# Expert up-projections rebuilt as split float32r matmuls, with the weight and row splitting spread over ScalarE, VectorE and GpSimd

A Trainium2 kernel in raw Bass, reviewed for correctness before it was run.

## The reference

~~~python
import numpy as np
import jax
import jax.numpy as jnp
def _softmax(x, axis=-1):
    return jax.nn.softmax(x, axis=axis)
def _gelu(x):
    return jax.nn.gelu(x, approximate=True)
def _silu(x):
    return jax.nn.silu(x)
def _sigmoid(x):
    return jax.nn.sigmoid(x)
def _layernorm(x, axis=-1, eps=1e-05):
    m = jnp.mean(x, axis=axis, keepdims=True)
    v = jnp.var(x, axis=axis, keepdims=True)
    return (x - m) / jnp.sqrt(v + eps)
def _scatter_add(tgt, idx, src, axis=0):
    return tgt.at[idx].add(src)
def _segment_sum(src, seg, n):
    return jax.ops.segment_sum(src, seg, n)
kernel_name = 'mk_adaln_d1_jaxref_r8_cdbb3a'
def setup_inputs(seed: int=0):
    np.random.seed(seed)
    _w = jnp.asarray
    def _L0_attn_setup():
        import jax, jax.numpy as jnp
        import numpy as np
        B, S, HID, QK, H = (2, 256, 256, 256, 16)
        DK, DV = (QK // H, HID // H)
        EPS = 1e-05
        key = jax.random.key(seed)
        ks = jax.random.split(key, 8)
        sd = 1.0 / np.sqrt(HID)
        inp = {'x': jax.random.normal(ks[0], (B, S, HID), jnp.float32), 'wq': jax.random.normal(ks[1], (HID, QK), jnp.float32) * sd, 'bq': jnp.zeros((QK,), jnp.float32), 'wk': jax.random.normal(ks[2], (HID, QK), jnp.float32) * sd, 'bk': jnp.zeros((QK,), jnp.float32), 'wv': jax.random.normal(ks[3], (HID, HID), jnp.float32) * sd, 'bv': jnp.zeros((HID,), jnp.float32), 'wg': jax.random.normal(ks[4], (HID, HID), jnp.float32) * sd, 'bg': jnp.zeros((HID,), jnp.float32), 'wo': jax.random.normal(ks[5], (HID, HID), jnp.float32) * sd, 'bo': jnp.zeros((HID,), jnp.float32), 'gn_w': jnp.ones((HID,), jnp.float32), 'gn_b': jnp.zeros((HID,), jnp.float32), 'gamma': 1.0 - jnp.exp(jnp.linspace(-np.log(32.0), -np.log(512.0), H)).astype(jnp.float32)}
        return inp
    _L0_attn_in = _L0_attn_setup()
    def _L0_ffn_setup():
        import jax, jax.numpy as jnp
        import numpy as np
        NUM_EXPERTS = 8
        TOP_K = 2
        EMB = 256
        MLP = 512
        B, S = (4, 128)
        key = jax.random.key(seed)
        ks = jax.random.split(key, 5)
        scale_x = 1.0
        return {'x': jax.random.normal(ks[0], (B, S, EMB), dtype=jnp.float32), 'gate_kernel': jax.random.normal(ks[1], (EMB, NUM_EXPERTS), dtype=jnp.float32) / np.sqrt(EMB), 'w0_kernel': jax.random.normal(ks[2], (NUM_EXPERTS, EMB, MLP), dtype=jnp.float32) / np.sqrt(EMB), 'w1_kernel': jax.random.normal(ks[3], (NUM_EXPERTS, EMB, MLP), dtype=jnp.float32) / np.sqrt(EMB), 'wo_kernel': jax.random.normal(ks[4], (NUM_EXPERTS, MLP, EMB), dtype=jnp.float32) / np.sqrt(MLP)}
    _L0_ffn_in = _L0_ffn_setup()
    _L0_c = _w((lambda *s: np.random.randn(*s).astype(np.float32) * 0.05)(4, 256))
    _L0_wmod = _w((lambda *s: np.random.randn(*s).astype(np.float32) * 0.05)(256, 6 * 256) * 256 ** (-0.5))
    _d = {'L0_attn_x': _L0_attn_in['x'], 'L0_attn_wq': _L0_attn_in['wq'], 'L0_attn_bq': _L0_attn_in['bq'], 'L0_attn_wk': _L0_attn_in['wk'], 'L0_attn_bk': _L0_attn_in['bk'], 'L0_attn_wv': _L0_attn_in['wv'], 'L0_attn_bv': _L0_attn_in['bv'], 'L0_attn_wg': _L0_attn_in['wg'], 'L0_attn_bg': _L0_attn_in['bg'], 'L0_attn_wo': _L0_attn_in['wo'], 'L0_attn_bo': _L0_attn_in['bo'], 'L0_attn_gn_w': _L0_attn_in['gn_w'], 'L0_attn_gn_b': _L0_attn_in['gn_b'], 'L0_attn_gamma': _L0_attn_in['gamma'], 'L0_ffn_gate_kernel': _L0_ffn_in['gate_kernel'], 'L0_ffn_w0_kernel': _L0_ffn_in['w0_kernel'], 'L0_ffn_w1_kernel': _L0_ffn_in['w1_kernel'], 'L0_ffn_wo_kernel': _L0_ffn_in['wo_kernel'], 'L0_c': _L0_c, 'L0_wmod': _L0_wmod}
    _x0 = _d['L0_attn_x']
    _d['L0_attn_x'] = jax.random.normal(jax.random.fold_in(jax.random.key(seed), 1), (4, 512, 256), dtype=_x0.dtype)
    del _x0
    return _d
def reference(L0_attn_x, L0_attn_wq, L0_attn_bq, L0_attn_wk, L0_attn_bk, L0_attn_wv, L0_attn_bv, L0_attn_wg, L0_attn_bg, L0_attn_wo, L0_attn_bo, L0_attn_gn_w, L0_attn_gn_b, L0_attn_gamma, L0_ffn_gate_kernel, L0_ffn_w0_kernel, L0_ffn_w1_kernel, L0_ffn_wo_kernel, L0_c, L0_wmod):
    def _L0_attn_ref(x, wq, bq, wk, bk, wv, bv, wg, bg, wo, bo, gn_w, gn_b, gamma):
        import jax, jax.numpy as jnp
        import numpy as np
        B, S, HID, QK, H = (2, 256, 256, 256, 16)
        DK, DV = (QK // H, HID // H)
        EPS = 1e-05
        b, s, hid = x.shape
        h = gamma.shape[0]
        dk = wq.shape[1] // h
        dv = hid // h
        q = (x @ wq + bq).reshape(b, s, h, dk).transpose(0, 2, 1, 3)
        k = (x @ wk + bk).reshape(b, s, h, dk).transpose(0, 2, 1, 3)
        v = (x @ wv + bv).reshape(b, s, h, dv).transpose(0, 2, 1, 3)
        idx = jnp.arange(s)
        diff = idx[:, None] - idx[None, :]
        expn = jnp.maximum(diff, 0).astype(x.dtype)
        dmask = jnp.where(diff >= 0, gamma[:, None, None] ** expn, 0.0)
        scores = jnp.einsum('bhnd,bhmd->bhnm', q, k) * dmask
        ret = jnp.einsum('bhnm,bhmv->bhnv', scores, v)
        mean = ret.mean(axis=(2, 3), keepdims=True)
        var = ((ret - mean) ** 2).mean(axis=(2, 3), keepdims=True)
        norm = (ret - mean) * jax.lax.rsqrt(var + EPS)
        norm = norm * gn_w.reshape(h, dv)[None, :, None, :] + gn_b.reshape(h, dv)[None, :, None, :]
        ro = norm.transpose(0, 2, 1, 3).reshape(b, s, hid)
        gate = jax.nn.silu(x @ wg + bg)
        out = gate * ro @ wo + bo
        return out
    def _L0_ffn_ref(x, gate_kernel, w0_kernel, w1_kernel, wo_kernel):
        import jax, jax.numpy as jnp
        import numpy as np
        NUM_EXPERTS = 8
        TOP_K = 2
        EMB = 256
        MLP = 512
        B, S = (4, 128)
        gate_logits = jnp.einsum('bsd,de->bse', x, gate_kernel)
        top_k_weights, top_k_indices = jax.lax.top_k(gate_logits, TOP_K)
        top_k_weights = jax.nn.softmax(top_k_weights.astype(jnp.float32), axis=-1).astype(x.dtype)
        one_hot = jax.nn.one_hot(top_k_indices, NUM_EXPERTS, dtype=x.dtype)
        combine = jnp.einsum('bsk,bske->bse', top_k_weights, one_hot)
        h0 = jnp.einsum('bsd,edm->bsem', x, w0_kernel)
        h1 = jnp.einsum('bsd,edm->bsem', x, w1_kernel)
        inter = jax.nn.silu(h0) * h1
        out = jnp.einsum('bse,bsem,emd->bsd', combine, inter, wo_kernel)
        return out
    x = L0_attn_x
    mod = (_silu(L0_c) @ L0_wmod).reshape(L0_c.shape[0], 6, 1, -1)
    sa, ca, ga, sb, cb, gb = (mod[:, 0], mod[:, 1], mod[:, 2], mod[:, 3], mod[:, 4], mod[:, 5])
    ga = (2 * (ga >= 0) - 1) * jnp.maximum(jnp.abs(ga), 0.25)
    gb = (2 * (gb >= 0) - 1) * jnp.maximum(jnp.abs(gb), 0.25)
    h = _layernorm(x, axis=-1) * (1 + ca) + sa
    x = x + ga * _L0_attn_ref(h, L0_attn_wq, L0_attn_bq, L0_attn_wk, L0_attn_bk, L0_attn_wv, L0_attn_bv, L0_attn_wg, L0_attn_bg, L0_attn_wo, L0_attn_bo, L0_attn_gn_w, L0_attn_gn_b, L0_attn_gamma)
    h = _layernorm(x, axis=-1) * (1 + cb) + sb
    x = x + gb * _L0_ffn_ref(h, L0_ffn_gate_kernel, L0_ffn_w0_kernel, L0_ffn_w1_kernel, L0_ffn_wo_kernel)
    return x
_drawn_inputs = setup_inputs
def setup_inputs(seed=0):
    import zlib
    import numpy as np
    out = dict(_drawn_inputs(seed))
    spreads = {'L0_attn_bq': (0.0, 0.45),
     'L0_attn_bk': (0.0, 0.39),
     'L0_attn_bv': (0.0, 0.381),
     'L0_attn_bg': (0.0, 0.438),
     'L0_attn_bo': (0.0, 0.286),
     'L0_attn_gn_w': (1.0, 0.2),
     'L0_attn_gn_b': (0.0, 0.416)}
    factors = {}
    for name, (base, spread) in spreads.items():
        noise = np.random.default_rng([zlib.crc32(name.encode()), seed]).standard_normal(out[name].shape)
        drawn = base * np.exp(spread * noise) if base else spread * noise
        out[name] = jnp.asarray(drawn.astype(out[name].dtype))
    for name, factor in factors.items():
        out[name] = (out[name] * factor).astype(out[name].dtype)
    return out
~~~

## The kernel before

This version passed the check below.

Parts that the change does not touch are left out, as marked.

~~~python
from contextlib import ExitStack
import concourse.bass as bass
from concourse import mybir
F32 = mybir.dt.float32
I32 = mybir.dt.int32
U32 = mybir.dt.uint32
ALU = mybir.AluOpType
ACT = mybir.ActivationFunctionType
AX = mybir.AxisListType
P = 128
B, S, D = 4, 512, 256
H, DH = 16, 16
FT = D // P
HPT = H // FT
NC = S // P
NTOK = B * S
E, F = 8, 512
KF = F // P
TOPK = 2
EPS = 1e-5
COMB, TOK, BAT, ROW = D, D + E, D + E + 1, D + E + 2
META = ROW - D
REGION = NTOK + P
PAD_ROW = E * REGION
N_TILES = (NTOK * TOPK + E * (P - 1)) // P
EARLY = 10
assert EARLY <= ((B - 1) * S * TOPK - E * (P - 1)) // P
WE = FT * F * 2 + KF * D
FRONT = [("hT0", "act"), ("hT1", "act"), ("q0", "act"), ("q1", "act"), ("k0", "act"), ("k1", "act"),
         ("g0", "act"), ("g1", "act"), ("v01", "dve"), ("kd01", "dve"), ("kd2", "dve"), ("v23", "dve")]
TAIL = [("st0", "dve"), ("h2T0", "act"), ("h2T1", "act"), ("st1", "dve"), ("logits", "dve"), ("st2", "dve"),
        ("rank", "dve"), ("gn", "dve"), ("wo01", "dve"), ("wo23", "dve")]
LATER = ("h2T0", "h2T1", "logits", "rank")
CREDIT = 2
class Ring:
# ... lines 36 to 43 left out
    def filled(self, b, name):
        return self.round(b, name) * len(self.names) + (self.names.index(name) + 1)
    def drains(self, b, name):
        return self.count(self.round(b, name), self.names.index(name))
    def count(self, r, i):
        w = self.who[i]
        return self.drained[w], r * self.who.count(w) + (CREDIT + self.who[:i + 1].count(w))
    def free(self, b, name):
        i, r = self.names.index(name), self.round(b, name)
        if i >= 2:
            return self.count(r, i - 2)
        w = self.who[i - 2]
        return self.drained[w], r * self.who.count(w) + (CREDIT - (1 - i))
def adaln_block(nc, x, wq, bq, wk, bk, wv, bv, wg, bg, wo, bo, gn_w, gn_b, gamma,
                gate_k, w0, w1, wo_e, c, wmod, out):
    ctx = ExitStack()
    with ctx:
        def sb(name, shape, dt=F32):
            return ctx.enter_context(nc.sbuf_tensor(name, shape, dt))
        def sem(name):
            return ctx.enter_context(nc.semaphore(name))
        ctx.enter_context(nc.allow_non_contiguous_dma(reason="small vectors"))
        routed = nc.dram_tensor("routed", [PAD_ROW + P, ROW], F32, kind="Internal").ap()
        gb_dram = nc.dram_tensor("gb_dram", [B, D], F32, kind="Internal").ap()
        gsc_dram = nc.dram_tensor("gsc_dram", [B, 3 * D], F32, kind="Internal").ap()
        xs = sb("xs", [P, B * NC, D])
        wq_s, wk_s, wv_s, wg_s, wo_s = (sb(n, [P, FT, D]) for n in ("wq_s", "wk_s", "wv_s", "wg_s", "wo_s"))
        gate_s = sb("gate_s", [P, FT, E])
        we = sb("we", [P, E, WE])
        wmod_s = we[:, E - 1, :].rearrange("p (k n) -> p k n", k=FT)
        siluT = sb("siluT", [P, FT, B])
        bq_s, bk_s, bg_s, bgh_s, gnw_s, gnb_s, gcol = (
# ... lines 76 to 121 left out
        pos, posk, posf = sb("pos", [P, NC, E]), sb("posk", [P, 2, NC, E]), sb("posf", [P, 2, NC])
        idx = sb("idx", [P, 2, NC], I32)
        cnt, cnti, tls, stc, enc, bas = (sb("cnt", [E, 1]), sb("cnti", [E, 1], I32), sb("tls", [E, 1]),
                                         sb("stc", [E, 1]), sb("enc", [E, 1]), sb("bas", [E, 1]))
        ecol_i, ecol, tile_i, tile_f = (sb("ecol_i", [E, 1], I32), sb("ecol", [E, 1]),
                                        sb("tile_i", [E, N_TILES], I32), sb("tile_f", [E, N_TILES]))
        ge, ine, row0 = (hT[0:E, 0, 64 * u:64 * u + N_TILES] for u in range(3))
        tab = hT[0:E, 1, 0:2 * N_TILES].rearrange("e (a n) -> e a n", a=2)
        tabi = [sb(f"tabi{u}", [1, 2, N_TILES], I32) for u in range(2)]
        base0, tlf, done = sb("base0", [E, 1]), sb("tlf", [E, 1]), sb("done", [E, 1])
        padr, padi = sb("padr", [1, E]), sb("padi", [1, E], I32)
        rows = [w[:, :, :].rearrange("p k n -> p (k n)")[:, 0:ROW] for w in (wq_s, wk_s)]
        rT = [xn[:, 2 * u, :].rearrange("p (k n) -> p k n", k=FT) for u in range(2)]
        eth = [sm[:, u, :] for u in range(2)]
        ein = [dmask[:, 4 * u:4 * u + 4, :].rearrange("p h n -> p (h n)") for u in range(2)]
        eit = [qx[:, u, 0:F].rearrange("p (k n) -> p k n", k=KF) for u in range(2)]
        ey = [wg_s[:, u, :] for u in range(2)]
        gbr = [wv_s[:, u, :] for u in range(2)]
        meta = [sb(f"meta{u}", [P, META]) for u in range(4)]
        ps = [ctx.enter_context(nc.psum_tensor(f"ps{i}", [P, 512], F32)) for i in range(8)]
        ret = [ps[0], ps[1]]
        sc = [ps[2], ps[3]]
        up_ps = [[ps[2], ps[3]], [ps[0], ps[1]]]
        down_ps = ps[6][:, 0:D]
        table_ps = ps[7][:, D:2 * D]
        front = Ring(FRONT, [ps[4], ps[5]], sem("front_full"), {"act": sem("front_act"), "dve": sem("front_dve")})
        tail = Ring(TAIL, [ps[6], ps[7]], sem("tail_full"), {"act": sem("tail_act"), "dve": sem("tail_dve")},
                    LATER)
        def sems(names):
            return [sem(n) for n in names.split()]
        c_in, wmod_in, small_in, w_in, wo_in, we_in, gsc_in = sems("c_in wmod_in small_in w_in wo_in we_in gsc_in")
# ... lines 153 to 156 left out
        tanh_c, silu_ready, setup_pe, modT_ready, modrow_ready, bgh_ready, setup_done = sems(
            "tanh_c silu_ready setup_pe modT_ready modrow_ready bgh_ready setup_done")
        gb_out, gsc_out, tmpl_out = sems("gb_out gsc_out tmpl_out")
        var1, rstd1, shift1, xn_ready, qd_ready, qx_pool, qx_act, z_ready = sems(
            "var1 rstd1 shift1 xn_ready qd_ready qx_pool qx_act z_ready")
        scored, masked, pv_done, state_up = sems("scored masked pv_done state_up")
        gn_stat, gn_full, gn_dev, grstd, gn_ab, ro_ready, prod_ready = sems(
            "gn_stat gn_full gn_dev grstd gn_ab ro_ready prod_ready")
        x2_out, x2_last, var2, rstd2, h2n_ready, h2m_ready, h2_ready, row_ready = sems(
            "x2_out x2_last var2 rstd2 h2n_ready h2m_ready h2_ready row_ready")
        vd_ready, vt_ready, msk_ready, idx_ready, scattered, h2_free = sems(
            "vd_ready vt_ready msk_ready idx_ready scattered h2_free")
        pad_ready, pad_early, pad_out, tls_ready, table_pe, tab_ready = sems(
            "pad_ready pad_early pad_out tls_ready table_pe tab_ready")
        row_in, gbr_in = sems("row_in0 row_in1"), sems("gbr_in0 gbr_in1")
        rt_full, rt_dve, row_used, up0_full, up1_full, th_done, in_done, it_full, it_act, dn_full, y_done = sems(
            "rt_full rt_dve row_used up0_full up1_full th_done in_done it_full it_act dn_full y_done")
        added, added_ok, pool_passed, dve_passed = sems("added added_ok pool_passed dve_passed")
        SMALL, CONSTS = 16 * 10, 12
        N_FRONT_CHAIN, N_TAIL_CHAIN = 4, 45
        def row_loads(i, s):
            if isinstance(i, int):
                return i // 2 + 1
            return loop_loads[0] + s // 2 + 1
        def gbr_value(i, s):
            return gbr_in[s % 2], 16 * row_loads(i, s)
        loop_loads = [None]
        def run_steps(eng, step, first=0):
            loops = (N_TILES - 1 - EARLY) // 4
            for i in range(first, EARLY):
                step(i, i)
            if eng is not nc.scalar:
                eng.wait_ge(tab_ready, 4)
            with eng.Fori(0, loops) as j:
                loop_loads[0] = 2 * j
                for s in range(EARLY, EARLY + 4):
                    step(4 * j + s, s)
            for i in range(EARLY + 4 * loops, N_TILES + 2):
                step(i, i)
        def table(i):
            return tabi[0] if isinstance(i, int) and i < EARLY else tabi[1]
        def heads(ap, pairs):
            base = [list(d) for d in ap.ap]
            return bass.AP(ap.tensor, ap.offset, [base[0], [4 * DH, pairs], [3 * DH, 2], [1, DH]])
        x_v = x.rearrange("b (t p) d -> b p t d", p=P)
        out_v = out[0:NTOK, :].rearrange("(b t p) d -> b p t d", p=P, t=NC)
        wk_v = lambda w: w.rearrange("(k p) n -> p k n", p=P)
        col = lambda v: v.rearrange("(k p) -> p k", p=P)
        wmod_v = wk_v(wmod)
        we_v = [(0, w0, FT, F), (FT * F, w1, FT, F), (2 * FT * F, wo_e, KF, D)]
        w0e = lambda e, k: we[:, e, k * F:(k + 1) * F]
        def tail_bank(b, name):
            return ps[7] if isinstance(b, int) and b == B - 1 and name in LATER else tail.bank(name)
        def wait(eng, pair):
            eng.wait_ge(pair[0], pair[1])
        def settle(eng, pairs, passed):
            for s, v in pairs:
                eng.wait_ge(s, v)
            eng.sem_inc(passed, 1)
        def tile_of_x(i):
            return xs[:, bass.ds(i, 1), :].rearrange("p a d -> p (a d)")
        def grp(b, n):
            return b * (4 * NC) + n
        block = ctx.enter_context(nc.Block())
        @block.sync
        def _(sp):
# ... lines 223 to 251 left out
            def store_x(b, done_sem):
                wait(sp, tail.drains(b, "wo23"))
                sp.dma_start(out_v[bass.ds(b, 1)].rearrange("b p t d -> p (b t) d"),
                             xs[:, bass.ds(b * NC, NC), :]).then_inc(done_sem, 16)
            with sp.Fori(0, B - 1) as b:
                store_x(b, x2_out)
            def load_rows(i, s):
                r = sp.value_load(table(i)[0:1, 0, bass.ds(i, 1)], min_val=0, max_val=PAD_ROW)
                sp.wait_ge(row_used, i + 1)
                sp.dma_start(rows[s % 2], routed[bass.ds(r, P), :]).then_inc(row_in[s % 2], 16)
            sp.wait_ge(tab_ready, 2)
            sp.wait_ge(h2_free, B)
            for i in range(EARLY):
# ... lines 265 to 267 left out
                if i == 7:
                    sp.wait_ge(pad_ready, 1)
                    for e in range(E):
                        r = sp.value_load(padi[0:1, e:e + 1], min_val=0, max_val=PAD_ROW - P)
                        sp.dma_start(routed[bass.ds(r, P), :], tmpl[:, :]).then_inc(pad_out, 16)
            sp.wait_ge(tab_ready, 4)
            sp.wait_ge(tmpl_out, 16)
            sp.wait_ge(pad_out, 16 * E)
# ... lines 276 to 284 left out
            sp.wait_ge(gb_out, 16)
            sp.wait_ge(added, 16 * N_TILES)
        @block.gpsimd
        def _(pool):
# ... lines 289 to 292 left out
            last.then_inc(const_zero, 1)
            pool.wait_ge(const_zero, 1)
            g.affine_select(out=ident[:, :], in_=ident[:, :], compare_op=ALU.not_equal, fill=1.0, base=0,
                            pattern=[[-1, P]], channel_multiplier=1).then_inc(const_ready, 1)
# ... lines 297 to 301 left out
            g.affine_select(out=hmask[:, :], in_=hmask[:, :], compare_op=ALU.is_ge, fill=0.0, base=0,
                            pattern=[[-DH, HPT]], channel_multiplier=1).then_inc(const_ready, 1)
            pool.wait_ge(const_ready, 4)
            g.affine_select(out=blk3, in_=blk3, compare_op=ALU.is_ge, fill=0.0, base=DH - 1,
                            pattern=[[DH, HPT], [0, DH]], channel_multiplier=-1).then_inc(const_ready, 1)
# ... lines 307 to 313 left out
            g.iota(ecol_i[:, :], [[0, 1]], base=0, channel_multiplier=1).then_inc(const_ready, 1)
            g.iota(tile_i[:, :], [[1, N_TILES]], base=0, channel_multiplier=0).then_inc(const_ready, 1)
            g.iota(tmpl[:, TOK:TOK + 1].bitcast(I32), [[0, 1]], base=NTOK, channel_multiplier=1).then_inc(tmpl_ready, 1)
            def power(out_, in_, n, done):
                g.tensor_tensor(out_, in_, mhalf[:, 0:n], ALU.pow).then_inc(done, 1)
            def expand_q(b, c):
                if c == 0:
                    wait(pool, front.drains(b, "q0"))
                pool.wait_ge(scored, grp(b, 4 + 4 * (c - 1) + 2))
                q = qT[:, 0, c * P:(c + 1) * P].unsqueeze(1).broadcast_to([P, HPT, P])
                m = hmask[:, :].unsqueeze(2).broadcast_to([P, HPT, P])
                g.tensor_tensor(qx[:, 0, :].rearrange("p (h n) -> p h n", h=HPT), q, m, ALU.mult).then_inc(qx_pool, 1)
            def group_power(b):
                wait(pool, tail.drains(b, "gn"))
                power(grs[:, :], gve[:, :], FT, grstd)
            def modulate(b):
                pool.wait_ge(var2, b + 1)
                power(rs2[:, :], ve2[:, :], NC, rstd2)
                hv = h2[:, :, 0:D]
                pool.wait_ge(h2n_ready, NC * b + NC)
                g.tensor_tensor(hv, hv, gsc[:, bass.ds(b, 1), 2 * D:3 * D].broadcast_to([P, NC, D]),
                                ALU.mult).then_inc(h2m_ready, 1)
                pool.wait_ge(h2m_ready, b + 1)
                g.tensor_tensor(hv, hv, gsc[:, bass.ds(b, 1), D:2 * D].broadcast_to([P, NC, D]),
                                ALU.add).then_inc(h2_ready, 1)
            def scatter(b, tiles):
                if 0 in tiles:
                    settle(pool, [(idx_ready, b + 1), (row_ready, b + 1)], pool_passed)
# ... lines 342 to 345 left out
            def scatter_done(b):
                pool.wait_ge(scattered, 16 * (TOPK * NC) * b + 16 * (TOPK * NC))
                pool.sem_inc(h2_free, 1)
            pool.wait_ge(dve_const, 2)
            pool.wait_ge(var1, 1)
            power(rs1[:, 0:NC], ve1[:, 0:NC], NC, rstd1)
            pool.sem_inc(h2_free, 1)
            pool.wait_ge(const_ready, CONSTS)
            expand_q(0, 0)
            pool.wait_ge(var1, 2)
            power(rs1[:, NC:B * NC], ve1[:, NC:B * NC], (B - 1) * NC, rstd1)
            for c in range(1, NC):
                expand_q(0, c)
            pool.wait_ge(gsc_in, 16)
            with pool.Fori(0, B - 1) as b:
                group_power(b)
                expand_q(b + 1, 0)
                modulate(b)
                expand_q(b + 1, 1)
                expand_q(b + 1, 2)
                expand_q(b + 1, 3)
                scatter(b, range(NC))
                scatter_done(b)
            def fetch_gb(i, s):
                settle(pool, [(row_used, i + 3), (y_done, i + 1)], pool_passed)
                g.indirect_dma_start(gbr[s % 2], None, gb_dram, bass.IndirectOffsetOnAxis(
                    ap=meta[s % 4][:, BAT - D:BAT - D + 1].bitcast(I32), axis=0)).then_inc(gbr_in[s % 2], 16)
            def add_rows(i, s, first=False, last=False):
                if not last:
                    fetch_gb(i + 1, s + 1)
                if not first:
                    pool.wait_ge(added, 16 * i)
                    pool.sem_inc(added_ok, 1)
                settle(pool, [(y_done, i + 3)], pool_passed)
                g.indirect_dma_start(out, bass.IndirectOffsetOnAxis(
                    ap=meta[s % 4][:, TOK - D:TOK - D + 1].bitcast(I32), axis=0), ey[s % 2], None,
                    compute_op=ALU.add).then_inc(added, 16)
            pool.sem_inc(added_ok, 4)
            pool.wait_ge(gb_out, 16)
            pool.wait_ge(x2_out, 16 * (B - 1))
            group_power(B - 1)
            fetch_gb(0, 0)
            modulate(B - 1)
            for i in range(EARLY):
                add_rows(i, i, first=i == 0)
                if i == 2:
                    scatter(B - 1, (0, 1))
                if i == 3:
                    scatter(B - 1, (2, 3))
            pool.wait_ge(x2_last, 16)
            loops = (N_TILES - 1 - EARLY) // 4
            with pool.Fori(0, loops) as j:
                for s in range(EARLY, EARLY + 4):
                    add_rows(4 * j + s, s)
            for i in range(EARLY + 4 * loops, N_TILES):
                add_rows(i, i, last=i == N_TILES - 1)
        @block.scalar
        def _(act):
            a = nc.scalar
            act.wait_ge(c_in, 16)
            a.activation(c_t, c_s, ACT.Tanh, scale=0.5).then_inc(tanh_c, 1)
            for s, v in ((bq_s, bq), (bk_s, bk), (bg_s, bg), (gnw_s, gn_w), (gnb_s, gn_b)):
                act.dma_start(s[:, :], col(v)).then_inc(small_in, 16)
# ... lines 409 to 414 left out
            def normed(b):
                for t in range(NC):
                    i = NC * b + t
                    a.activation(xn[:, t, :], tile_of_x(i), ACT.Identity, scale=rs1[:, bass.ds(i, 1)],
                                 bias=nmr1[:, bass.ds(i, 1)]).then_inc(xn_ready, 1)
            def features(b):
                for ft in range(FT):
                    act.wait_ge(front.full, front.filled(b, f"hT{ft}"))
                    a.activation(hT[:, ft, :], front.bank(f"hT{ft}")[:, :], ACT.Identity,
                                 scale=ca1T[:, ft, bass.ds(b, 1)], bias=saT[:, ft, bass.ds(b, 1)])\
                        .then_inc(front.drained["act"], 1)
            def bias(b, n, dst, vec, tiles=range(FT)):
                for ft in tiles:
                    act.wait_ge(front.full, front.filled(b, f"{n}{ft}"))
# ... lines 429 to 437 left out
            def expand_q(b, c):
                if c == 0:
                    wait(act, front.drains(b, "q1"))
                act.wait_ge(scored, grp(b, 4 + 4 * (c - 1) + 4))
                for h in range(HPT):
                    a.activation(qx[:, 1, h * P:(h + 1) * P], qT[:, 1, c * P:(c + 1) * P], ACT.Copy,
# ... lines 444 to 449 left out
            def h2_features(b):
                for ft in range(FT):
                    act.wait_ge(tail.full, tail.filled(b, f"h2T{ft}"))
                    a.copy(h2T[:, ft, :], tail_bank(b, f"h2T{ft}")[:, :]).then_inc(tail.drained["act"], 1)
            def top_tanh(b):
                act.wait_ge(vd_ready, b + 1)
# ... lines 456 to 489 left out
                expand_q(b + 1, 2)
            b = B - 1
            expand_q(b, 3)
            act.sem_inc(it_act, 1)
            def turn_back(i, s):
                act.wait_ge(it_full, i + 3)
                act.wait_ge(dn_full, i + 1)
                a.copy(eit[s % 2], ps[5][:, :].rearrange("p (k n) -> p k n", k=KF)).then_inc(it_act, 1)
            def tanh_part(i, s):
                act.wait_ge(up0_full, i + 1)
                act.wait_ge(in_done, 2 * i + 2)
                a.activation(eth[s % 2], up_ps[s % 2][0][:, :], ACT.Tanh, scale=0.5).then_inc(th_done, 1)
            def act_step(i, s):
                if not (isinstance(i, int) and not 0 <= i - 1 < N_TILES):
                    turn_back(i - 1, s - 1)
                if not (isinstance(i, int) and i >= N_TILES):
                    tanh_part(i, s)
            group_normed(b)
            for i in range(4):
                act_step(i, i)
                if i == 2:
                    h2_features(b)
                if i == 3:
                    top_tanh(b)
            run_steps(act, act_step, first=4)
        @block.vector
        def _(dve):
            v = nc.vector
            class Chain:
                def __init__(self, s, per):
# ... lines 520 to 549 left out
            v.tensor_copy(siluT[:, :, :], ps[4][:, 0:FT * B].rearrange("p (k b) -> p k b", k=FT))\
                .then_inc(silu_ready, 1)
            def norm_stats(chain, first, n, tiles, st, mv, ve, ready, between=None):
                for t in range(n):
                    chain.inc(v.bn_stats(st[:, tiles + t, :], tile_of_x(first + t)))
# ... lines 555 to 638 left out
            def rows_k(b):
                for n, c0, m in (("kd01", 0, 2), ("kd2", 2, 1)):
                    dve.wait_ge(front.full, front.filled(b, n))
                    v.tensor_tensor(kd[:, c0:c0 + m, :].rearrange("p c (h d) -> p c h d", d=DH),
                                    front.bank(n)[:, 0:m * D].rearrange("p (c h d) -> p c h d", c=m, d=DH),
                                    kdec[:, :].unsqueeze(1).unsqueeze(3).broadcast_to([P, m, H, DH]),
                                    ALU.mult).then_inc(front.drained["dve"], 1)
            def chunk_dve(b, c, between={}):
                if c < NC - 1:
                    n = f"st{c}"
# ... lines 649 to 663 left out
                for g in range(4):
                    n = 4 * c + g
                    dve.wait_ge(scored, grp(b, n) + (4 + 1))
                    dve.wait_ge(pv_done, grp(b, n) + 1)
                    v.tensor_tensor(sm[:, g, :], sc[n % 2][:, :],
                                    dmask[:, 4 * g:4 * g + 4, :].rearrange("p h n -> p (h n)"),
                                    ALU.mult).then_inc(masked, 1)
                    for step in between.get(g, ()):
                        step()
            def group_norm(b, between=None):
                tl.start(b)
                settle(dve, [(pv_done, grp(b, 4 * NC) + 4)], dve_passed)
# ... lines 676 to 693 left out
                tl.link(v.tensor_tensor(gt[:, :], gav[:, :, 0], gA[:, :], ALU.mult))
                v.tensor_tensor(gB[:, :], gnb_s[:, :], gt[:, :], ALU.subtract).then_inc(gn_ab, 1)
            def gated(b):
                for ft in range(FT):
# ... lines 698 to 701 left out
            def attention_out(b):
                for n, t0 in (("wo01", 0), ("wo23", 2)):
# ... lines 704 to 708 left out
                    v.tensor_tensor(xv, xv, att, ALU.add).then_inc(tail.drained["dve"], 1)
            def second_stats(b, between=None):
                settle(dve, [tail.drains(b, "wo23")], dve_passed)
                norm_stats(tl, NC * b, NC, 0, st2, mv2, ve2, var2, between)
            def second_norm(b):
                dve.wait_ge(rstd2, b + 1)
                dve.wait_ge(h2_free, b + 1)
                for t in range(NC):
                    v.tensor_scalar(h2[:, t, 0:D], tile_of_x(NC * b + t), mv2[:, t, 0:1], rs2[:, t:t + 1],
                                    ALU.subtract, ALU.mult).then_inc(h2n_ready, 1)
            def take_logits(b):
                dve.wait_ge(tail.full, tail.filled(b, "logits"))
                v.tensor_copy(lg[:, :, :], tail_bank(b, "logits")[:, 0:NC * E].rearrange("p (t e) -> p t e", e=E))\
                    .then_inc(tail.drained["dve"], 1)
            def choose_top(b):
# ... lines 724 to 726 left out
                tl.wait()
                v.tensor_tensor(vd[:, :], mx[:, :, 0], mx[:, :, 1], ALU.subtract).then_inc(vd_ready, 1)
            def choose_places(b):
                for t in range(NC):
# ... lines 731 to 817 left out
            def tiles_before(rnd):
# ... lines 819 to 821 left out
                tb.link(v.tensor_copy(tlf[:, :], cnti[:, :]))
                v.tensor_tensor(tls[:, :], tlf[:, :], done[:, :], ALU.subtract).then_inc(tls_ready, 1)
            def tile_columns(rnd):
                dve.wait_ge(table_pe, 3 * rnd + 2)
# ... lines 826 to 836 left out
                if not rnd:
                    tb.link(v.tensor_scalar(done[:, :], stc[:, :], -1.0, float(EARLY), ALU.mult, ALU.add))
                    tb.link(v.scalar_tensor_tensor(out=done[:, :], in0=done[:, :], scalar=0.0, in1=tls[:, :],
                                                   op0=ALU.max, op1=ALU.min))
                tb.link(v.tensor_tensor(tab[:, 0, :], row0, ine, ALU.mult))
                v.tensor_scalar(tab[:, 1, :], ine, ecol[:, 0:1], None, ALU.mult).then_inc(tls_ready, 1)
            def table_rows(rnd):
                dve.wait_ge(table_pe, 3 * rnd + 3)
                if rnd:
                    tb.link(v.tensor_copy(tabi[1][:, :, 0:EARLY], tabi[0][:, :, 0:EARLY]))
                lo, hi = (EARLY, N_TILES) if rnd else (0, EARLY)
                v.tensor_scalar(tabi[rnd][:, 0, lo:hi], table_ps[0:1, 128 + lo:128 + hi], float(PAD_ROW), None,
                                ALU.add).then_inc(tab_ready, 1)
                v.tensor_copy(tabi[rnd][:, 1, lo:hi], table_ps[0:1, 128 + N_TILES + lo:128 + N_TILES + hi])\
                    .then_inc(tab_ready, 1)
                dve.wait_ge(tab_ready, 2 * rnd + 2)
            def take_rows(i, s):
                dve.wait_ge(rt_full, i + 1)
                v.tensor_copy(rT[s % 2], ps[4][:, 0:D].rearrange("p (k n) -> p k n", k=FT)).then_inc(rt_dve, 1)
                dve.wait_ge(added_ok, i + 1)
                v.tensor_copy(meta[s % 4][:, :].bitcast(I32), rows[s % 2][:, D:ROW].bitcast(I32)).then_inc(row_used, 1)
            def silu_mul(i, s):
                dve.wait_ge(th_done, i + 1)
                v.scalar_tensor_tensor(out=eth[s % 2], in0=eth[s % 2], scalar=1.0, in1=up_ps[s % 2][0][:, :],
                                       op0=ALU.add, op1=ALU.mult).then_inc(in_done, 1)
            def hidden(i, s):
                dve.wait_ge(up1_full, i + 1)
                dve.wait_ge(in_done, 2 * i + 5)
                dve.wait_ge(it_full, i + 1)
                v.tensor_tensor(ein[s % 2], eth[s % 2], up_ps[s % 2][1][:, :], ALU.mult).then_inc(in_done, 1)
            def weighted(i, s):
                e = dve.value_load(table(i)[0:1, 1, bass.ds(i, 1)], min_val=0, max_val=E - 1)
                dve.wait_ge(dn_full, i + 3)
                wait(dve, gbr_value(i, s))
                dve.wait_ge(added_ok, i + 3)
                v.scalar_tensor_tensor(out=ey[s % 2], in0=down_ps,
                                       scalar=meta[s % 4][:, bass.ds(e, 1)], in1=gbr[s % 2],
                                       op0=ALU.mult, op1=ALU.mult).then_inc(y_done, 1)
            def dve_step(i, s):
                const = isinstance(i, int)
                if not (const and not 0 <= i - 1 < N_TILES):
                    hidden(i - 1, s - 1)
                if not (const and not 0 <= i - 2 < N_TILES):
                    weighted(i - 2, s - 2)
                if not (const and not 0 <= i + 1 < N_TILES):
                    take_rows(i + 1, s + 1)
                if not (const and not 0 <= i < N_TILES):
                    silu_mul(i, s)
            b = B - 1
            dve.sem_inc(row_used, 2)
            dve.sem_inc(in_done, 4)
            dve.sem_inc(y_done, 2)
            tiles_of_experts(0)
            chunk_dve(b, 3, {0: [lambda: tiles_before(0)], 2: [lambda: tile_columns(0)]})
            table_rows(0)
            group_norm(b, between=lambda: take_rows(0, 0))
            take_rows(1, 1)
            gated(b)
            silu_mul(0, 0)
            hidden(0, 0)
            attention_out(b)
            wait(dve, tail.drains(b, "wo23"))
            dve.sem_inc(tail.drained["dve"], 2)
            silu_mul(1, 1)
            take_rows(2, 2)
            second_stats(b)
            second_norm(b)
            for i in range(2, 8):
                dve_step(i, i)
                if i == 3:
                    take_logits(b)
                    choose_top(b)
                    choose_places(b)
                    choose_weights(b)
                    dve.sem_inc(tail.drained["dve"], 1)
                elif i == 4:
                    places(b)
                    rows_of_tokens(b)
# ... lines 915 to 923 left out
        def _(pe):
# ... lines 925 to 940 left out
            def turn_x(b):
                for ft in range(FT):
# ... lines 943 to 948 left out
                    last.then_inc(front.full, 1)
            def project(b, w, s, tiles=range(FT), between=None):
                for ft in tiles:
                    n = f"{w}{ft}"
# ... lines 953 to 968 left out
            def rows_v(b, n, t0):
# ... lines 970 to 974 left out
                last.then_inc(front.full, 1)
            def chunk_pe(b, c, between=None):
                cs = slice(c * P, (c + 1) * P)
                if c == 0:
# ... lines 979 to 1002 left out
                for g in range(4):
# ... lines 1004 to 1006 left out
                    elif g == 2:
                        pe.wait_ge(qx_act, NC * HPT * b + HPT * (c + 1))
                    pe.wait_ge(masked, grp(b, n) + 1)
                    mm(sc[n % 2][:, :], kT[:, ft, cs], qx[:, ft, (g % 2) * 512:(g % 2 + 1) * 512],
                       start=True, stop=True).then_inc(scored, 1)
                if between is not None:
                    between()
                for g in range(4):
                    n, ft = 4 * c + g, g // 2
                    pe.wait_ge(masked, grp(b, n) + (1 + 2))
                    for i in range(4):
                        j, q = (4 * (g % 2) + i) // 2, i % 2
                        at = ft * D + j * 4 * DH + q * 2 * DH
                        last = mm(ret[ft][32 * j:32 * j + 32, cs], vx[:, c, at:at + 2 * DH],
                                  sm[:, g, i * P:(i + 1) * P], start=c == 0 and q == 0, stop=q == 1,
                                  skip_group_check=True)
                    last.then_inc(pv_done, 1)
            def average(b):
                pe.wait_ge(gn_stat, b + 1)
# ... lines 1026 to 1059 left out
            def rank(b):
# ... lines 1061 to 1063 left out
                mm(tail_bank(b, "rank")[:, 0:NC * E], tri[:, :], mv, start=True, stop=True)
                mm(tail_bank(b, "rank")[:, 64:64 + NC * E], ones[:, :], mv, start=True, stop=True).then_inc(tail.full, 1)
            turn_x(0)
            for m in range(2):
# ... lines 1068 to 1102 left out
            def counts(rnd):
                if rnd:
                    pe.wait_ge(pad_ready, 1)
                else:
                    pe.wait_ge(pad_early, 1)
                mm(table_ps[0:E, 0:1], carry[:, 0, :], ident[:, 0:1], start=True, stop=True).then_inc(table_pe, 1)
            def firsts(rnd):
                pe.wait_ge(tls_ready, 2 * rnd + 1)
                mm(table_ps[0:E, 1:2], tri[0:E, 0:E], tls[:, :], start=True, stop=True).then_inc(table_pe, 1)
            def fold(rnd):
                pe.wait_ge(tls_ready, 2 * rnd + 2)
                mm(table_ps[0:1, 128:128 + 2 * N_TILES], ones[0:E, 0:1], tab[:, :, :].rearrange("e a n -> e (a n)"),
                   start=True, stop=True).then_inc(table_pe, 1)
            def weights(e, o, n):
                return we[:, bass.ds(e, 1), o:o + n].rearrange("p a n -> p (a n)")
            def turn_rows(i, s):
                pe.wait_ge(row_in[s % 2], 16 * row_loads(i, s))
                if not (isinstance(i, int) and i < 1):
                    pe.wait_ge(rt_dve, i)
                for k in range(FT):
                    last = tr(ps[4][:, k * P:(k + 1) * P], rows[s % 2][:, k * P:(k + 1) * P], ident[:, :])
                last.then_inc(rt_full, 1)
            def up(i, s, e, which, done):
                for k in range(FT):
                    last = mm(up_ps[s % 2][which][:, :], rT[s % 2][:, k, :],
                              weights(e, (which * FT + k) * F, F), start=k == 0, stop=k == FT - 1)
                last.then_inc(done, 1)
            def turn_hidden(i, s):
                pe.wait_ge(in_done, 2 * i + 6)
                pe.wait_ge(it_act, i + 1)
                for k in range(KF):
                    last = tr(ps[5][:, k * P:(k + 1) * P], ein[s % 2][:, k * P:(k + 1) * P], ident[:, :])
                last.then_inc(it_full, 1)
            def down(i, s):
                e = pe.value_load(table(i)[0:1, 1, bass.ds(i, 1)], min_val=0, max_val=E - 1)
                pe.wait_ge(it_act, i + 2)
                pe.wait_ge(y_done, i + 2)
                for k in range(KF):
                    last = mm(down_ps, eit[s % 2][:, k, :], weights(e, 2 * FT * F + k * D, D),
                              start=k == 0, stop=k == KF - 1)
                last.then_inc(dn_full, 1)
            def pe_step(i, s, between=None, before_down=None):
                const = isinstance(i, int)
                here = not (const and i >= N_TILES)
                before = not (const and not 0 <= i - 1 < N_TILES)
                if here:
                    e = pe.value_load(table(i)[0:1, 1, bass.ds(i, 1)], min_val=0, max_val=E - 1)
                    pe.wait_ge(rt_dve, i + 1)
                    pe.wait_ge(in_done, 2 * i + 2)
                    up(i, s, e, 0, up0_full)
                if between is not None:
                    between()
                if before:
                    turn_hidden(i - 1, s - 1)
                if not (const and i + 1 >= N_TILES):
                    turn_rows(i + 1, s + 1)
                if here:
                    up(i, s, e, 1, up1_full)
                if before_down is not None:
                    before_down()
                if before:
                    down(i - 1, s - 1)
            b = B - 1
            counts(0)
            chunk_pe(b, 3, between=lambda: firsts(0))
            fold(0)
            pe.wait_ge(tab_ready, 2)
            pe.wait_ge(we_in, 16 * 3 * E)
            pe.sem_inc(it_full, 2)
            pe.sem_inc(dn_full, 2)
# ... lines 1173 to 1197 left out
_INS = ["attn_x", "attn_wq", "attn_bq", "attn_wk", "attn_bk", "attn_wv", "attn_bv", "attn_wg", "attn_bg", "attn_wo",
        "attn_bo", "attn_gn_w", "attn_gn_b", "attn_gamma", "ffn_gate_kernel", "ffn_w0_kernel", "ffn_w1_kernel",
        "ffn_wo_kernel", "c", "wmod"]
def kernel(**inputs):
# ... lines 1202 to 1207 left out
    for name in _INS:
        a = _np.ascontiguousarray(inputs[f"L0_{name}"])
        arrays[f"in_{name}_dram"] = a
        args.append(nc.dram_tensor(f"in_{name}_dram", a.shape, _mybir.dt.from_np(a.dtype), kind="ExternalInput").ap())
    o = nc.dram_tensor("out_0_dram", [NTOK + P, D], F32, kind="ExternalOutput").ap()
# ... lines 1213 to 1216 left out
~~~

## The change

The two up-projections of each expert tile stop using plain fp32 matmuls. Each operand is split into a float32r high part and a float32r remainder, and three products (hi·hi, lo·hi, hi·lo) accumulate in PSUM. ScalarE copies out the high halves of both weight matrices, VectorE computes the remainder of `w0`, GpSimd the remainder of `w1`, and VectorE splits the turned rows. The halves live in `xn`, `vx`, `qT` and `kT`, which are no longer needed after the last batch's attention, and the last scatters are spread out to leave GpSimd time.

~~~diff
--- before.py
+++ after.py
@@ -1,8 +1,9 @@
 from contextlib import ExitStack
 import concourse.bass as bass
 from concourse import mybir
 F32 = mybir.dt.float32
+F32R = mybir.dt.float32r
 I32 = mybir.dt.int32
 U32 = mybir.dt.uint32
 ALU = mybir.AluOpType
 ACT = mybir.ActivationFunctionType
@@ -57,9 +58,11 @@
 def adaln_block(nc, x, wq, bq, wk, bk, wv, bv, wg, bg, wo, bo, gn_w, gn_b, gamma,
                 gate_k, w0, w1, wo_e, c, wmod, out):
     ctx = ExitStack()
     with ctx:
+        offset = {}
         def sb(name, shape, dt=F32):
+            offset[name] = nc.sbuf_base
             return ctx.enter_context(nc.sbuf_tensor(name, shape, dt))
         def sem(name):
             return ctx.enter_context(nc.semaphore(name))
         ctx.enter_context(nc.allow_non_contiguous_dma(reason="small vectors"))
@@ -130,9 +133,15 @@
         tabi = [sb(f"tabi{u}", [1, 2, N_TILES], I32) for u in range(2)]
         base0, tlf, done = sb("base0", [E, 1]), sb("tlf", [E, 1]), sb("done", [E, 1])
         padr, padi = sb("padr", [1, E]), sb("padi", [1, E], I32)
         rows = [w[:, :, :].rearrange("p k n -> p (k n)")[:, 0:ROW] for w in (wq_s, wk_s)]
-        rT = [xn[:, 2 * u, :].rearrange("p (k n) -> p k n", k=FT) for u in range(2)]
+        def half(name, shape, place, of):
+            return nc.alloc_sbuf_tensor_at(name, shape, F32R, offset=offset[place] + 4 * of)
+        rT_halves = half("rT_halves", [P, 2, 2, FT, P], "xn", 0)
+        rT_hi, rT_lo = ([rT_halves[:, u, v, :, :] for u in range(2)] for v in range(2))
+        w0_halves = half("w0_halves", [P, 2, FT * F], "vx", 0)
+        w1_hi, w1_lo = half("w1_hi", [P, FT * F], "qT", 0), half("w1_lo", [P, FT * F], "kT", 0)
+        w_hi, w_lo = [w0_halves[:, 0, :], w1_hi[:, :]], [w0_halves[:, 1, :], w1_lo[:, :]]
         eth = [sm[:, u, :] for u in range(2)]
         ein = [dmask[:, 4 * u:4 * u + 4, :].rearrange("p h n -> p (h n)") for u in range(2)]
         eit = [qx[:, u, 0:F].rearrange("p (k n) -> p k n", k=KF) for u in range(2)]
         ey = [wg_s[:, u, :] for u in range(2)]
@@ -170,9 +179,10 @@
             "pad_ready pad_early pad_out tls_ready table_pe tab_ready")
         row_in, gbr_in = sems("row_in0 row_in1"), sems("gbr_in0 gbr_in1")
         rt_full, rt_dve, row_used, up0_full, up1_full, th_done, in_done, it_full, it_act, dn_full, y_done = sems(
             "rt_full rt_dve row_used up0_full up1_full th_done in_done it_full it_act dn_full y_done")
-        added, added_ok, pool_passed, dve_passed = sems("added added_ok pool_passed dve_passed")
+        added, added_ok, pool_passed, dve_passed, act_passed = sems("added added_ok pool_passed dve_passed act_passed")
+        rt_hi, w_hi_ready, w_lo_ready = sem("rt_hi"), sems("w0_hi_ready w1_hi_ready"), sems("w0_lo_ready w1_lo_ready")
         SMALL, CONSTS = 16 * 10, 12
         N_FRONT_CHAIN, N_TAIL_CHAIN = 4, 45
         def row_loads(i, s):
             if isinstance(i, int):
@@ -184,16 +194,17 @@
         def run_steps(eng, step, first=0):
             loops = (N_TILES - 1 - EARLY) // 4
             for i in range(first, EARLY):
                 step(i, i)
-            if eng is not nc.scalar:
-                eng.wait_ge(tab_ready, 4)
+            eng.wait_ge(tab_ready, 4)
             with eng.Fori(0, loops) as j:
                 loop_loads[0] = 2 * j
                 for s in range(EARLY, EARLY + 4):
                     step(4 * j + s, s)
             for i in range(EARLY + 4 * loops, N_TILES + 2):
                 step(i, i)
+        def expert_up(e, which):
+            return we[:, bass.ds(e, 1), which * FT * F:(which + 1) * FT * F].rearrange("p a n -> p (a n)")
         def table(i):
             return tabi[0] if isinstance(i, int) and i < EARLY else tabi[1]
         def heads(ap, pairs):
             base = [list(d) for d in ap.ap]
@@ -369,8 +380,13 @@
             def fetch_gb(i, s):
                 settle(pool, [(row_used, i + 3), (y_done, i + 1)], pool_passed)
                 g.indirect_dma_start(gbr[s % 2], None, gb_dram, bass.IndirectOffsetOnAxis(
                     ap=meta[s % 4][:, BAT - D:BAT - D + 1].bitcast(I32), axis=0)).then_inc(gbr_in[s % 2], 16)
+            def weights_lo(i, s):
+                e = pool.value_load(table(i)[0:1, 1, bass.ds(i, 1)], min_val=0, max_val=E - 1)
+                pool.wait_ge(w_hi_ready[1], i + 1)
+                g.tensor_tensor(w_lo[1], expert_up(e, 1), w_hi[1].bitcast(F32), ALU.subtract)\
+                    .then_inc(w_lo_ready[1], 1)
             def add_rows(i, s, first=False, last=False):
                 if not last:
                     fetch_gb(i + 1, s + 1)
                 if not first:
@@ -379,22 +395,28 @@
                 settle(pool, [(y_done, i + 3)], pool_passed)
                 g.indirect_dma_start(out, bass.IndirectOffsetOnAxis(
                     ap=meta[s % 4][:, TOK - D:TOK - D + 1].bitcast(I32), axis=0), ey[s % 2], None,
                     compute_op=ALU.add).then_inc(added, 16)
+                if not (isinstance(i, int) and i + 3 >= N_TILES):
+                    weights_lo(i + 3, s + 3)
             pool.sem_inc(added_ok, 4)
             pool.wait_ge(gb_out, 16)
             pool.wait_ge(x2_out, 16 * (B - 1))
             group_power(B - 1)
+            pool.wait_ge(tab_ready, 2)
+            weights_lo(0, 0)
             fetch_gb(0, 0)
+            weights_lo(1, 1)
             modulate(B - 1)
+            weights_lo(2, 2)
             for i in range(EARLY):
                 add_rows(i, i, first=i == 0)
-                if i == 2:
-                    scatter(B - 1, (0, 1))
-                if i == 3:
-                    scatter(B - 1, (2, 3))
+                if i == 4:
+                    pool.wait_ge(tab_ready, 4)
+                if 2 <= i < 2 + NC:
+                    scatter(B - 1, (i - 2,))
             pool.wait_ge(x2_last, 16)
-            loops = (N_TILES - 1 - EARLY) // 4
+            loops = (N_TILES - 3 - EARLY) // 4
             with pool.Fori(0, loops) as j:
                 for s in range(EARLY, EARLY + 4):
                     add_rows(4 * j + s, s)
             for i in range(EARLY + 4 * loops, N_TILES):
@@ -498,13 +520,25 @@
             def tanh_part(i, s):
                 act.wait_ge(up0_full, i + 1)
                 act.wait_ge(in_done, 2 * i + 2)
                 a.activation(eth[s % 2], up_ps[s % 2][0][:, :], ACT.Tanh, scale=0.5).then_inc(th_done, 1)
+            def weights_hi(i, s, which):
+                e = act.value_load(table(i)[0:1, 1, bass.ds(i, 1)], min_val=0, max_val=E - 1)
+                if not (isinstance(i, int) and i == 0):
+                    settle(act, [((up0_full, up1_full)[which], i)], act_passed)
+                a.copy(w_hi[which], expert_up(e, which)).then_inc(w_hi_ready[which], 1)
             def act_step(i, s):
                 if not (isinstance(i, int) and not 0 <= i - 1 < N_TILES):
                     turn_back(i - 1, s - 1)
                 if not (isinstance(i, int) and i >= N_TILES):
                     tanh_part(i, s)
+                if not (isinstance(i, int) and i + 1 >= N_TILES):
+                    for which in range(2):
+                        weights_hi(i + 1, s + 1, which)
+            act.wait_ge(tab_ready, 2)
+            act.wait_ge(pv_done, grp(b, 4 * NC) + 4)
+            for which in range(2):
+                weights_hi(0, 0, which)
             group_normed(b)
             for i in range(4):
                 act_step(i, i)
                 if i == 2:
@@ -851,9 +885,12 @@
                     .then_inc(tab_ready, 1)
                 dve.wait_ge(tab_ready, 2 * rnd + 2)
             def take_rows(i, s):
                 dve.wait_ge(rt_full, i + 1)
-                v.tensor_copy(rT[s % 2], ps[4][:, 0:D].rearrange("p (k n) -> p k n", k=FT)).then_inc(rt_dve, 1)
+                turned = ps[4][:, 0:D].rearrange("p (k n) -> p k n", k=FT)
+                v.tensor_copy(rT_hi[s % 2], turned).then_inc(rt_hi, 1)
+                dve.wait_ge(rt_hi, i + 1)
+                v.tensor_tensor(rT_lo[s % 2], turned, rT_hi[s % 2].bitcast(F32), ALU.subtract).then_inc(rt_dve, 1)
                 dve.wait_ge(added_ok, i + 1)
                 v.tensor_copy(meta[s % 4][:, :].bitcast(I32), rows[s % 2][:, D:ROW].bitcast(I32)).then_inc(row_used, 1)
             def silu_mul(i, s):
                 dve.wait_ge(th_done, i + 1)
@@ -871,8 +908,13 @@
                 dve.wait_ge(added_ok, i + 3)
                 v.scalar_tensor_tensor(out=ey[s % 2], in0=down_ps,
                                        scalar=meta[s % 4][:, bass.ds(e, 1)], in1=gbr[s % 2],
                                        op0=ALU.mult, op1=ALU.mult).then_inc(y_done, 1)
+            def weights_lo(i, s):
+                e = dve.value_load(table(i)[0:1, 1, bass.ds(i, 1)], min_val=0, max_val=E - 1)
+                dve.wait_ge(w_hi_ready[0], i + 1)
+                v.tensor_tensor(w_lo[0], expert_up(e, 0), w_hi[0].bitcast(F32), ALU.subtract)\
+                    .then_inc(w_lo_ready[0], 1)
             def dve_step(i, s):
                 const = isinstance(i, int)
                 if not (const and not 0 <= i - 1 < N_TILES):
                     hidden(i - 1, s - 1)
@@ -881,25 +923,29 @@
                 if not (const and not 0 <= i + 1 < N_TILES):
                     take_rows(i + 1, s + 1)
                 if not (const and not 0 <= i < N_TILES):
                     silu_mul(i, s)
+                if not (const and i + 1 >= N_TILES):
+                    weights_lo(i + 1, s + 1)
             b = B - 1
             dve.sem_inc(row_used, 2)
             dve.sem_inc(in_done, 4)
             dve.sem_inc(y_done, 2)
             tiles_of_experts(0)
             chunk_dve(b, 3, {0: [lambda: tiles_before(0)], 2: [lambda: tile_columns(0)]})
             table_rows(0)
-            group_norm(b, between=lambda: take_rows(0, 0))
+            group_norm(b, between=lambda: (weights_lo(0, 0), take_rows(0, 0)))
             take_rows(1, 1)
             gated(b)
             silu_mul(0, 0)
             hidden(0, 0)
+            weights_lo(1, 1)
             attention_out(b)
             wait(dve, tail.drains(b, "wo23"))
             dve.sem_inc(tail.drained["dve"], 2)
             silu_mul(1, 1)
             take_rows(2, 2)
+            weights_lo(2, 2)
             second_stats(b)
             second_norm(b)
             for i in range(2, 8):
                 dve_step(i, i)
@@ -1121,12 +1167,18 @@
                     pe.wait_ge(rt_dve, i)
                 for k in range(FT):
                     last = tr(ps[4][:, k * P:(k + 1) * P], rows[s % 2][:, k * P:(k + 1) * P], ident[:, :])
                 last.then_inc(rt_full, 1)
-            def up(i, s, e, which, done):
+            def up(i, s, which, done):
+                dst = up_ps[s % 2][which][:, :]
+                pe.wait_ge(w_hi_ready[which], i + 1)
                 for k in range(FT):
-                    last = mm(up_ps[s % 2][which][:, :], rT[s % 2][:, k, :],
-                              weights(e, (which * FT + k) * F, F), start=k == 0, stop=k == FT - 1)
+                    mm(dst, rT_hi[s % 2][:, k, :], w_hi[which][:, k * F:(k + 1) * F], start=k == 0, stop=False)
+                    mm(dst, rT_lo[s % 2][:, k, :], w_hi[which][:, k * F:(k + 1) * F], start=False, stop=False)
+                pe.wait_ge(w_lo_ready[which], i + 1)
+                for k in range(FT):
+                    last = mm(dst, rT_hi[s % 2][:, k, :], w_lo[which][:, k * F:(k + 1) * F],
+                              start=False, stop=k == FT - 1)
                 last.then_inc(done, 1)
             def turn_hidden(i, s):
                 pe.wait_ge(in_done, 2 * i + 6)
                 pe.wait_ge(it_act, i + 1)
@@ -1145,20 +1197,19 @@
                 const = isinstance(i, int)
                 here = not (const and i >= N_TILES)
                 before = not (const and not 0 <= i - 1 < N_TILES)
                 if here:
-                    e = pe.value_load(table(i)[0:1, 1, bass.ds(i, 1)], min_val=0, max_val=E - 1)
                     pe.wait_ge(rt_dve, i + 1)
                     pe.wait_ge(in_done, 2 * i + 2)
-                    up(i, s, e, 0, up0_full)
+                    up(i, s, 0, up0_full)
                 if between is not None:
                     between()
                 if before:
                     turn_hidden(i - 1, s - 1)
                 if not (const and i + 1 >= N_TILES):
                     turn_rows(i + 1, s + 1)
                 if here:
-                    up(i, s, e, 1, up1_full)
+                    up(i, s, 1, up1_full)
                 if before_down is not None:
                     before_down()
                 if before:
                     down(i - 1, s - 1)
~~~

## The check

The check is the build for the chip, then a run in the instruction-level simulator with its race detector on. The run must end, and the outputs must be finite and agree with the reference within bounds. The ways it can end:

A. it passes
B. a data race: two accesses to the same memory (SBUF, PSUM or DRAM) that nothing orders, a PSUM bank conflict among them
C. a semaphore race: a wait that different increments can meet, or an increment or clear that is not ordered with a wait and can change what the wait sees
D. deadlock or hang: instructions wait on each other for ever, whether the build finds the cycle, the simulator stops, or the run times out
E. NaN or inf turns up in an output or on the way
F. wrong values: finite, but they differ from the reference by more than the check allows
G. a read of memory that was never written or still holds another tile's data, or an access out of bounds
H. the build refuses the kernel: no space, an operand or instruction that the hardware rules do not allow, or a check of the builder such as low-precision accumulation
I. the chip stops the program with an error

## The review, before the run

**Expert weights in `we` (least trusted).** Before the change, TensorE was the only reader of the expert weights in `we`. It is guarded by `pe.wait_ge(we_in, 16 * 3 * E)`, placed after `chunk_pe(b, 3, ...)`, `fold(0)` and `pe.wait_ge(tab_ready, 2)`.

Now three more engines read `we` through `expert_up`. ScalarE's first read, `weights_hi(0, 0, which)`, is preceded only by `act.wait_ge(tab_ready, 2)` and `act.wait_ge(pv_done, grp(b, 4 * NC) + 4)`. The `up*_full` settle is skipped for `i == 0`.

- The last `pv_done` is raised inside `chunk_pe(b, 3)`, before TensorE waits for `we_in`.
- `tab_ready` 2 follows `fold(0)`, which also precedes that wait.

Neither carries the completion of the weight DMAs. VectorE's `weights_lo(0, 0)` itself waits only for `w_hi_ready[0]`, and it runs before `take_rows(0, 0)`, whose `rt_full` would also have carried TensorE's wait. GpSimd's `weights_lo(0, 0)` has `tab_ready` and `w_hi_ready[1]`. No visible line orders the DMA writes of `we` before ScalarE's read. The DMA page of the Trainium skill says only the full completion count shows that data has landed. The data may well be there in time, but a happens-before detector would still report it. From tile 1 on, `up0_full` and `up1_full` carry the order.

**GpSimd's wait at `i == 4` (second doubt).** After `add_rows(4)`, `added_ok` is 4 + 4 = 8. GpSimd then waits for `tab_ready` 4.
- VectorE's `take_rows(8)`, in `dve_step(7)`, needs `added_ok` 9, which only `add_rows(5)` gives.
- If `table_rows(1)` runs after `dve_step(7)`, as `for i in range(2, 8)` suggests, this is a cycle. If it runs by the end of `i == 6`, it is safe.
- Those lines are hidden. The table is first needed by `weights_lo(10)` in `add_rows(7)`. A hang here would come after tile 0's race.

**Reuse of the halves.** Safe in steady state.
- `weights_hi(i)` waits for `up*_full` ≥ i, so the previous tile's matmuls are done.
- Those matmuls waited for `w_lo_ready`, so the readers of the old `w_hi` are done too.
- `w_lo` writers follow `w_hi_ready`, which inherits the same order.

**Aliases.** Sizes match: `vx` 2048 floats, `qT` and `kT` 1024 each, `xn` 1024. The final `pv_done` covers the old readers of `vx`, `kT` and `qT`. `offset[name] = nc.sbuf_base` assumes that the allocator does not align afterwards; this is a small risk.

**Rows.** `take_rows` waits for `rt_hi` before subtracting, and `rt_dve` follows the second read of `ps[4]`. `turn_rows` waits for `rt_dve`. Safe.

**Pipeline cycles.** `weights_lo(i + 3)` in `add_rows(i)` needs `up(i+2, 1)`. That needs `added_ok` of at most i + 4, and `add_rows(i)` has raised it to 4 + i. Safe.

**Loop bounds.** `N_TILES` is 39. GpSimd loops (39−3−10)//4 = 6 times, covering tiles 10 to 33, and `weights_lo` reaches 36. The tail does 37 and 38. ScalarE loops 7 times and `weights_hi` ends at 38. Counts match.

**Table on ScalarE.** `act_step(9)` reads `tabi[1]` before its own `tab_ready` 4 wait. `up0_full` 10 follows `rt_dve` 10, which should follow `table_rows(1)`. Probably safe.

**PSUM groups.** Each bank has one `start` on the first matmul and one `stop` on the last. Safe.

**Numerics and dtypes.** The operands are written as float32r by the copies and subtractions. Only lo·lo is dropped, and routing stays in fp32. A float32r output on GpSimd is a slight build risk.

A 0.17, B 0.48, C 0.02, D 0.21, E 0.01, F 0.03, G 0.03, H 0.05, I 0.00

Forecast: B

## The result

The version failed with a data race.

~~~text
RaceCondition: Single-core race (core 0)
READ(we) without proper synchronization with prior op WRITE(we) that updates we_in to 16, but this READ only waited on we_in >= 0. The prior op is SDMA packets on HWDGE queue of SP (qSPDynamicHW) engines 0,1,2,3,4,5,6,7,8,9,10,11,12,13,14,15 (#15 on engine 0).
Prior Instruction I-73 :  SP DMACopy out=[dt.float32@we_set:[[24576, 128], [512, 2], [1, 512]]] in=[dt.float32@in_ffn_w0_kernel_dram_set:[[512, 128], [65536, 2], [1, 512]]] queue=qSPDynamicHW mode=Copy oob_is_err=True cce_op=AluOpType.bypass single_packet=False ant_dge_precooked=True  update:S[we_in]+=16
Current Instruction I-1641 : ACT TensorCopy out=[dt.float32r@w0_halves_50_set:[[2048, 128], [1, 1024]]] in=[dt.float32@we_set:R[Activation_tmp_1646][[24576, 128], [1, 1024]]]  update:S[w0_hi_ready]++1
~~~

## The repair

A later version passed the same check. Against the failing version:

~~~diff
--- before.py
+++ after.py
@@ -404,19 +404,19 @@
             group_power(B - 1)
             pool.wait_ge(tab_ready, 2)
             weights_lo(0, 0)
             fetch_gb(0, 0)
             weights_lo(1, 1)
             modulate(B - 1)
             weights_lo(2, 2)
             for i in range(EARLY):
                 add_rows(i, i, first=i == 0)
-                if i == 4:
+                if i == EARLY - 4:
                     pool.wait_ge(tab_ready, 4)
                 if 2 <= i < 2 + NC:
                     scatter(B - 1, (i - 2,))
             pool.wait_ge(x2_last, 16)
             loops = (N_TILES - 3 - EARLY) // 4
             with pool.Fori(0, loops) as j:
                 for s in range(EARLY, EARLY + 4):
                     add_rows(4 * j + s, s)
             for i in range(EARLY + 4 * loops, N_TILES):
@@ -529,18 +529,19 @@
             def act_step(i, s):
                 if not (isinstance(i, int) and not 0 <= i - 1 < N_TILES):
                     turn_back(i - 1, s - 1)
                 if not (isinstance(i, int) and i >= N_TILES):
                     tanh_part(i, s)
                 if not (isinstance(i, int) and i + 1 >= N_TILES):
                     for which in range(2):
                         weights_hi(i + 1, s + 1, which)
             act.wait_ge(tab_ready, 2)
+            act.wait_ge(we_in, 16 * 3 * E)
             act.wait_ge(pv_done, grp(b, 4 * NC) + 4)
             for which in range(2):
                 weights_hi(0, 0, which)
             group_normed(b)
             for i in range(4):
                 act_step(i, i)
                 if i == 2:
                     h2_features(b)
                 if i == 3:
~~~

## Which parts matter

Each of these was run through the same check:

- only the part of the repair at lines 413 to 413 (from `if i == 4:`) of the failing version: failed with a data race, as before
- only the part of the repair at lines 538 to 538 (from `act.wait_ge(pv_done, grp(b, 4 * NC) + 4)`) of the failing version: deadlocked ("DeadlockException: Deadlock detected! / simulate(): machine quiescent with 11 timeline(s) still parked — deadlock: /   core 0 I-2026: parked on SemWait { wait: SyncWait { sync_type: semaphore, id: 186, ant_name: Some("it_full"), wait_mode: sem_ge_imm, wait_value: Some(10), wait_reg: None }, receive_overhead_ns: 4 }")

## Why

**The fault.** Every reader of the expert weights in `we` must follow the DMA writes that raise `we_in`. All of those writes have landed once the count reaches 16 * 3 * 8 = 384.

Among the lines shown, only TensorE waits for this: `pe.wait_ge(we_in, 16 * 3 * E)`. It does so after `chunk_pe(b, 3, ...)`, `fold(0)` and `pe.wait_ge(tab_ready, 2)`. That was enough while TensorE alone read the expert weights. The change adds reads on ScalarE, VectorE and GpSimd through `expert_up`.

ScalarE's first read is `weights_hi(0, 0, which)`. Two new waits stand directly in front of it, `act.wait_ge(tab_ready, 2)` and `act.wait_ge(pv_done, grp(b, 4 * NC) + 4)`.
- The last `pv_done` increment is in `chunk_pe(b, 3)`, before TensorE reaches its `we_in` wait.
- `tab_ready` 2 comes from VectorE after `fold(0)`, also before it.
- The settle on `up0_full` or `up1_full`, which would carry TensorE's wait, is skipped for `i == 0`.

So nothing on ScalarE's path carries a `we_in` count, and the tool prints "this READ only waited on we_in >= 0". The flagged pair is the load of a `w0` matrix into `we` and the ScalarE copy into `w0_halves` that raises `w0_hi_ready`. By the code, the unordered copy with `which` 0 is the one for tile 0, since later tiles go through the settle.

**The repair of the race.** `act.wait_ge(we_in, 16 * 3 * E)` before the first `weights_hi` orders ScalarE after every weight load. It is a cure, because it waits for the data itself. VectorE's and GpSimd's `weights_lo` need no such line, since each waits for `w_hi_ready`, which ScalarE raises afterwards. The repaired version passes with the one wait.

**A second fault behind it.** With only the `we_in` line, the run deadlocks. With only the `i == EARLY - 4` line, the race remains. Both lines are needed, and the moved wait has nothing to do with the race.

In GpSimd's order, `add_rows(4)` leaves `added_ok` at 4 + 4 = 8. Then comes `pool.wait_ge(tab_ready, 4)`, and only after that `add_rows(5)`, which raises it to 9. In VectorE's order, `dve_step(7)` runs `take_rows(8)`, which needs `added_ok` 9, and ends with `weights_lo(8)`.

If `table_rows(1)` comes later than that on VectorE, GpSimd waits for VectorE's table and VectorE waits for GpSimd's `add_rows(5)`. The others then stop in turn. TensorE in `up(8, 0)` waits for `w_lo_ready[0]` 9, before its `turn_hidden(7)`. ScalarE in `turn_back(7)` waits for `it_full` 7 + 3 = 10, the value in the message.

Moving the wait to after `add_rows(6)` lifts `added_ok` to 10, so that count lets VectorE through `take_rows(9)`. It still stands before `weights_lo(10)` inside `add_rows(7)`, which is GpSimd's first read of `tabi[1]`.

**Not settled.** The call of `table_rows(1)` is in lines left out, so its place is inferred from the deadlock and the repair. The message names neither the engine nor the tile of I-2026. No run shows whether tile 0 would have read wrong weights.

## On a chip

Yes, it could: the Trainium skill's DMA page says only the full completion count means the data has landed, and its architecture page says the engines synchronise only through semaphores. A late load would let ScalarE copy stale bytes for tile 0. Nothing shown tells whether the loads are ever that late.

## The review in hindsight

The forecast was right, and so was the cause. The deciding step was to notice that `we` had gained three readers and to ask what each had waited for: "Neither carries the completion of the weight DMAs." The review placed both of ScalarE's waits before TensorE's `we_in` wait in code order, and saw that the settle is skipped for `i == 0`. It also kept apart "The data may well be there in time" and what a detector reports.

The second doubt, the GpSimd wait at `i == 4`, was real too. The count of 8 against the 9 that `take_rows(8)` needs is the arithmetic that fits the deadlock in the run with only the `we_in` line. The review left it open because the call of `table_rows(1)` is not printed, which is fair, and it rightly put the race first.

One step could have gone further: VectorE's and GpSimd's first reads were listed beside ScalarE's. GpSimd also passes the `gn` wait of `group_power(B - 1)`, and the lines that would settle what that wait carries are left out. Whatever their other waits carry, both reads follow `w_hi_ready`, so one wait on ScalarE orders all three, as the passing version shows.

## What to carry to other kernels

When work on a loaded buffer moves to another engine, list the waits of the old reader and check that the new reader's own chain of waits contains the load's full completion count. A semaphore raised by the old reader carries its wait only if the increment comes after that wait in the old reader's program order. Look hardest at the first trip, where the steady-state wait is skipped. After the first failure is repaired, recount every wait that was newly placed in a loop, since a deadlock can stand behind the race.
